# A change to a kernel

A Trainium2 kernel in raw Bass. Each change is traced through the code before it is run; then its result is given, and at the end why.

## The inputs

From the reference program:

~~~python
kernel_name = 'mk_flamingo_gated_d1_seqx_r2_b094e6'
~~~

The reference program's inputs, by name, type and shape:

~~~text
x: float32 [2, 1024, 2048]
ctx_4096: float32 [2, 2048, 2048]
g_xattn: float32 [1]
g_ffn: float32 [1]
L0_xattn_x1_scale: float32 [1]
L0_xattn_x1_zp: float32 [1]
L0_xattn_x2_scale: float32 [1]
L0_xattn_x2_zp: float32 [1]
L0_ffn_W_up: float32 [2048, 2048]
L0_ffn_gate_w: float32 [4, 2048]
L0_ffn_expert_bias: float32 [4]
L0_ffn_lora_A: float32 [4, 8, 2048]
L0_ffn_lora_B: float32 [4, 2048, 8]
~~~

## The kernel

This version passes the check below. Parts that the changes do not touch are left out, as marked.

~~~python
import concourse.bass as bass
from concourse import mybir
from contextlib import ExitStack
F32, BF16, F16, I32 = mybir.dt.float32, mybir.dt.bfloat16, mybir.dt.float16, mybir.dt.int32
ALU = mybir.AluOpType
ACT = mybir.ActivationFunctionType
AX = mybir.AxisListType
P = 128
MAGIC = float(2 ** 23)
EPS = 1e-5
def build(nc, x, ctx, w, b_t, scal, out):
    ROWS, D = x.shape
    TILES = ROWS // P
    KT = D // P
    PER = TILES // 2
    NB = 512
    NCH = D // NB
    E, R = 4, 8
    EXT = E + E * R
    WC = D + EXT
    CUT = [0, 416, 832, 1248, 1666, WC]
    GROUP = 8
    XB = 3
    FIRST_SUM = 7
    YS = 2.0 ** 9
    WS = 2.0 ** 14
    UN = 1.0 / (YS * WS)
    x_t = x.rearrange("(t p) d -> t p d", p=P)
    c_t = ctx.rearrange("(n p) d -> n p d", p=P)
    w_t = w.rearrange("(n p) d -> n p d", p=P)
    o_t = out.rearrange("(t p) d -> t p d", p=P)
    NCTX = c_t.shape[0]
    h_t = nc.dram_tensor("h_scratch", (TILES, P, D), F32).ap()
    bst_d = nc.dram_tensor("b_stack_scratch", (P, 2 * D), BF16).ap()
    es = ExitStack()
    with es:
        def sb(name, shape, dt):
            return es.enter_context(nc.sbuf_tensor(name, shape, dt))
        def sem(name):
            return es.enter_context(nc.semaphore(name))
        ARENA = 2 * KT * WC
        SHIFT = ARENA - NCTX * D
        arena = sb("arena", [P, ARENA], F16)
        X = sb("rows", [P, XB, D], F32)
        T = sb("normed", [P, D], F32)
        HL = sb("halves", [P, 2, D], F16)
        YT = sb("rows_T", [P, 2, KT, 2, P], F16)
        S0 = sb("stage0", [P, WC], F32)
        S1 = sb("stage1", [P, WC], F32)
        q1 = HL[:, 0, :].bitcast(BF16)
        q1T = YT[:, 1].rearrange("p k h m -> p (k h m)").bitcast(BF16).rearrange(
            "p (b k m) -> p b k m", b=2, k=KT)
        S2 = YT[:, 0].rearrange("p k h m -> p (k h m)").bitcast(F32)
        stages = [S0[:, 0:D], S1[:, 0:D], S2]
        Bst = S1[:, :].bitcast(BF16)[:, 0:2 * D].rearrange("p (j n) -> p j n", j=2)
        arena_bf = arena[:, :].bitcast(BF16)
        def Q(n):
            if isinstance(n, int):
                return arena_bf[:, SHIFT + n * D:SHIFT + (n + 1) * D]
            return arena_bf[:, bass.ds(n * D + SHIFT, D)]
        def W(kt, half, a=0, b=WC):
            if isinstance(kt, int):
                return arena[:, (2 * kt + half) * WC + a:(2 * kt + half) * WC + b]
            return arena[:, bass.ds((kt * 2 + half) * WC + a, b - a)]
        tb = arena[:, ARENA - 12 * D // 1 // 2 * 2:].rearrange("p (a n) -> p a n", n=D)
        braw = arena[:, ARENA - 2 * D:].bitcast(F32)
        bres = arena[:, ARENA - 4 * D:ARENA - 2 * D].bitcast(F32)
        bA = arena_bf[:, ARENA - 6 * D:ARENA - 5 * D]
        bB = arena_bf[:, ARENA - 5 * D:ARENA - 4 * D]
        NS = 10
        sc = sb("scal", [P, NS], F32)
        dv = sb("derived", [P, 24], F32)
        idb = sb("ident_bf", [P, P], BF16)
        idh = sb("ident_h", [P, P], F16)
        d1 = sb("delta1_parts", [P, 3, P], BF16)
        bn = sb("bn", [P, 4, 6], F32)
        ln = sb("ln", [P, 12], F32)
        rsum = sb("rsum", [P, 2], F32)
        wsum = sb("wsum", [P, KT], F32)
        wp = sb("wpow", [P, KT], F32)
        wa = sb("wscale", [P, KT], F32)
        wc = sb("wback", [P, KT], F32)
        rt = sb("route", [P, 3, E], F32)
        prio = sb("prio", [P, E], F32)
        rm = sb("route_max", [P, 2], F32)
        z = sb("z", [P, 3, E * R], F32)
        zb = sb("z_stack", [P, 2, 4, E * R], BF16)
        zT = sb("z_stack_T", [P, 2, P], BF16)
        names = ("rs1 rs2 c1 c2 m1 m2 dl1 dl2 tx tf coef cd ce pm PM rPM sc2 gs dh dm ct ctb").split()
        V = {n: dv[:, i:i + 1] for i, n in enumerate(names)}
        s1, z1, s2, z2, gx, gf = (sc[:, i:i + 1] for i in range(6))
        bias_row = sc[:, 6:6 + E]
        mean, var = ln[:, 0:1], ln[:, 1:2]
        ve, sd, u, au, bu, rstd, nmr = (ln[:, i:i + 1] for i in range(2, 9))
        bank = [es.enter_context(nc.psum_tensor(f"bank{i}", [P, NB], F32)) for i in range(8)]
        TR = [bank[5][:, :], bank[6][:, :]]
        ZP = bank[7][:, 0:P].bitcast(BF16)
        ztr = ZP.rearrange("p (j m) -> p j m", j=2)
        s_scal = sem("scal_loaded"); s_braw = sem("b_loaded"); s_bst = sem("b_stack_parked")
        s_bback = sem("b_stack_loaded")
        s_x = sem("row_tile_loaded"); s_st = sem("row_tile_stored")
        s_c = [sem(f"ctx_loaded{i}") for i in range(3)]
        s_w0 = sem("w_loaded0"); s_w1 = sem("w_loaded1")
        s_id = sem("constants_made"); s_dv = sem("derived_step"); s_tanh = sem("tanh_done")
        s_pool = sem("pool_step")
        s_bn = sem("bn_done"); s_ag = sem("aggr_done"); s_ve = sem("var_eps"); s_sd = sem("sd_done")
        s_nt = sem("newton_step"); s_norm = sem("normed"); s_relu = sem("relu_done"); s_clip = sem("clipped")
        s_q1 = sem("q1_ready"); s_xp = sem("x_corrected"); s_rs = sem("row_term")
        s_tr = sem("transposed"); s_ev = sem("transposes_out")
        s_mm = sem("chunk_done"); s_epi = sem("chunk_out")
        s_cr = sem("ctx_relu"); s_cc = sem("ctx_clipped"); s_q2 = sem("ctx_ready")
        s_sum = sem("w_abs_sum"); s_wp = sem("w_pow"); s_wa = sem("w_scale"); s_hi = sem("w_high")
        s_lo = sem("w_ready"); s_fr = sem("ctx_tile_free")
        s_pm = sem("pow_max"); s_PM = sem("pow_max_all"); s_sc = sem("scales_ready")
        s_yh = sem("y_high"); s_yl = sem("y_low"); s_yt = sem("yT_group"); s_ye = sem("yT_out")
        s_m2 = sem("chunk2_done"); s_dl = sem("delta_done"); s_rt = sem("route_step"); s_zs = sem("z_stack_ready")
        s_zt = sem("z_transposed"); s_ze = sem("zT_ready"); s_e2 = sem("chunk2_out")
        block = es.enter_context(nc.Block())
        def Xt(t):
            return X[:, t % XB, :]
        def Xc(t, a, b):
            if isinstance(t, int):
                return X[:, t % XB, a:b]
            return X[:, t % XB, a:b]
        @block.sync
        def _(sp):
            def row(t, src):
                if not isinstance(t, int) or t >= XB:
                    sp.wait_ge(s_st, 16 * (t - XB + 1))
                if not isinstance(t, int) or t >= 1:
                    sp.wait_ge(s_x, 16 * t)
                sp.dma_start(Xt(t), src).then_inc(s_x, 16)
            def ctx_tile(n, i):
                if not isinstance(n, int) or n >= 3:
                    sp.wait_ge(s_q2, n - 2)
                sp.dma_start(stages[i], c_t[n]).then_inc(s_c[i], 16)
            def load_w(buf, n):
                sp.dma_start(buf[:, :], w_t[n]).then_inc(s_w0 if buf is S0 else s_w1, 16)
            sp.dma_start(sc[:, :], scal).then_inc(s_scal, 16)
            row(0, x_t[0])
            for i in range(3):
# ... lines 142 to 155 left out
            ctx_tile(31, 1)
            sp.wait_ge(s_q2, 31)
            load_w(S0, FIRST_SUM)
            row(7, x_t[7])
            with sp.Fori(0, 2) as g:
                for i in range(4):
                    if i == 0:
                        sp.wait_ge(s_q2, NCTX)
                    sp.wait_ge(s_sum, 4 * g + max(i, 1))
                    load_w(S0 if i % 2 else S1, g * 4 + i + FIRST_SUM + 1)
                row(g + 8, x_t[g + 8])
            sp.wait_ge(s_sum, 8)
            load_w(S1, 0)
            row(10, x_t[10])
            with sp.Fori(1, 6) as j:
                sp.wait_ge(s_lo, j)
                load_w(S1, j)
                row(j + 10, x_t[j + 10])
            sp.wait_ge(s_lo, 6)
            load_w(S1, 6)
            row(TILES, h_t[0])
            for n in range(FIRST_SUM, KT):
                sp.wait_ge(s_sum, 9)
                if n > FIRST_SUM:
                    sp.wait_ge(s_lo, n - 1)
                load_w(S0 if n % 2 else S1, n)
                if n == FIRST_SUM:
                    row(TILES + 1, h_t[1])
            sp.wait_ge(s_lo, 15)
            sp.wait_ge(s_bst, 16)
            sp.dma_start(Bst.rearrange("p j n -> p (j n)"), bst_d).then_inc(s_bback, 16)
            with sp.Fori(2, TILES) as s:
                row(s + TILES, h_t[s])
        @block.gpsimd
        def _(pool):
            for qd in range(4):
                pool.dma_start(braw[32 * qd:32 * qd + 32, :], b_t).then_inc(s_braw, 16)
            for m in (idb, idh):
                nc.gpsimd.memset(m[:, :], 0.0).then_inc(s_pool, 1)
            for e in range(E):
                nc.gpsimd.memset(prio[:, e:e + 1], float(E - e)).then_inc(s_id, 1)
            nc.gpsimd.memset(d1[:, :, :], 0.0).then_inc(s_id, 1)
            pool.wait_ge(s_pool, 2)
            for m in (idb, idh):
                nc.gpsimd.affine_select(out=m[:, :], in_=m[:, :], compare_op=ALU.not_equal, fill=1.0, base=0,
                                        pattern=[[-1, P]], channel_multiplier=1).then_inc(s_id, 1)
            pool.wait_ge(s_braw, 64)
            nc.gpsimd.tensor_copy(bA, braw).then_inc(s_pool, 1)
            pool.wait_ge(s_pool, 3)
            nc.gpsimd.tensor_tensor(bres, braw, bA, ALU.subtract).then_inc(s_pool, 1)
            pool.wait_ge(s_pool, 4)
            nc.gpsimd.tensor_copy(bB, bres).then_inc(s_pool, 1)
            pool.wait_ge(s_pool, 5)
            nc.gpsimd.tensor_tensor(bres, bres, bB, ALU.subtract).then_inc(s_pool, 1)
            pool.wait_ge(s_pool, 6)
            nc.gpsimd.tensor_copy(bA[32:64, :], bB[32:64, :]).then_inc(s_pool, 1)
            nc.gpsimd.tensor_copy(bA[96:128, :], bB[96:128, :]).then_inc(s_pool, 1)
            nc.gpsimd.tensor_copy(bB[0:32, :], bres[0:32, :]).then_inc(s_pool, 1)
            nc.gpsimd.tensor_copy(bB[64:96, :], bres[64:96, :]).then_inc(s_pool, 1)
            pool.wait_ge(s_pool, 8)
            nc.gpsimd.tensor_copy(bB[32:64, :], braw[32:64, :]).then_inc(s_pool, 1)
            pool.wait_ge(s_pool, 11)
            pool.dma_start(bst_d[:, 0:D], bA).then_inc(s_bst, 8 * 2)
            pool.wait_ge(s_bst, 16)
            pool.dma_start(bst_d[:, D:2 * D], bB).then_inc(s_bst, 16)
            pool.wait_ge(s_pm, 1)
            nc.gpsimd.partition_all_reduce(V["PM"], V["pm"], P, bass.bass_isa.ReduceOp.max).then_inc(s_PM, 1)
            pool.wait_ge(s_bst, 32)
        @block.scalar
        def _(act):
            A = nc.scalar.activation
            def sqrt(t):
                act.wait_ge(s_ve, t + 1)
                A(sd, ve, ACT.Sqrt).then_inc(s_sd, 1)
            def relu(t):
                act.wait_ge(s_norm, t + 1)
                A(T[:, :], T[:, :], ACT.Relu, bias=z1, scale=V["rs1"]).then_inc(s_relu, 1)
            def quant(t):
                act.wait_ge(s_clip, t + 1)
                if not isinstance(t, int) or t >= 1:
                    act.wait_ge(s_tr, 2 * t)
                    act.wait_ge(s_xp, t)
# ... lines 238 to 245 left out
            def store(t, dst):
                act.wait_ge(s_epi, NCH * (t + 1))
                if not isinstance(t, int) or t >= 1:
                    act.wait_ge(s_st, 16 * t)
                act.dma_start(dst, Xt(t)).then_inc(s_st, 16)
            def store2(s):
                act.wait_ge(s_e2, 5 * (s + 1))
                act.wait_ge(s_st, 16 * (s + TILES))
                act.dma_start(o_t[s], Xt(s + TILES)).then_inc(s_st, 16)
            def evac(t, g, par):
                act.wait_ge(s_tr, 2 * t + g + 1)
                if not isinstance(t, int) or t >= 2:
                    act.wait_ge(s_mm, NCH * (t - 1))
                A(q1T[:, par, GROUP * g:GROUP * (g + 1), :].rearrange("p k m -> p (k m)"),
                  TR[g].bitcast(BF16), ACT.Copy).then_inc(s_ev, 1)
            def ctx_relu(n, i, count):
                act.wait_ge(s_c[i], 16 * (count + 1))
                A(stages[i], stages[i], ACT.Relu, bias=z2, scale=V["rs2"]).then_inc(s_cr, 1)
            def abs_sum(n, buf, count, dst):
                act.wait_ge(s_w0 if buf is S0 else s_w1, 16 * count)
                A(dst, buf[:, :], ACT.Abs, accum_out=wsum[:, n:n + 1] if isinstance(n, int)
                  else wsum[:, bass.ds(n, 1)]).then_inc(s_sum, 1)
            def w_high(n, buf):
                act.wait_ge(s_wa, n + 1)
                A(W(n, 0), buf[:, :], ACT.Identity, scale=wa[:, n:n + 1] if isinstance(n, int)
                  else wa[:, bass.ds(n, 1)]).then_inc(s_hi, 1)
            def y_high(s):
                act.wait_ge(s_norm, s + TILES + 1)
                if isinstance(s, int) and s == 0:
                    act.wait_ge(s_tr, 2 * TILES)
                else:
                    act.wait_ge(s_yt, 4 * s)
                    act.wait_ge(s_yl, s)
                A(HL[:, 0, :], Xt(s + TILES), ACT.Identity, bias=nmr, scale=rstd).then_inc(s_yh, 1)
            def z_out(s):
                act.wait_ge(s_zt, s + 1)
                if not isinstance(s, int) or s >= 1:
                    act.wait_ge(s_dl, 5 * s)
                A(zT[:, :, :].rearrange("p j m -> p (j m)"), ZP, ACT.Copy).then_inc(s_ze, 1)
            act.wait_ge(s_scal, 16)
            A(V["tx"], gx, ACT.Tanh).then_inc(s_tanh, 1)
            A(V["tf"], gf, ACT.Tanh).then_inc(s_tanh, 1)
            flag2 = act.alloc_register("delta2_bits")
            act.wait_ge(s_id, 8 + E)
            act.reg_load(flag2, V["dl2"][0:1, :].bitcast(I32))
            sqrt(0); relu(0)
            ctx_relu(0, 0, 0)
            quant(0)
            for i in (1, 2):
                ctx_relu(i, i, 0)
            for g in range(2):
                evac(0, g, 0)
            with act.Fori(1, 3) as g:
                for i in range(3):
                    ctx_relu(g * 3 + i, i, g)
# ... lines 301 to 309 left out
            def period(j, par, extra_early, extra_late):
                sqrt(j + 1); relu(j + 1)
                extra_early()
                quant(j + 1)
                store(j - 1, h_t[j - 1])
                extra_late()
                for g in range(2):
                    evac(j + 1, g, par)
# ... lines 318 to 328 left out
            def slot_sum(n):
                act.wait_ge(s_mm, NCH * PER)
                abs_sum(n, S1, n + 5, arena[:, n * 2 * WC:(n + 1) * 2 * WC].bitcast(F32) if isinstance(n, int)
                        else arena[:, bass.ds(n * (2 * WC), 2 * WC)].bitcast(F32))
# ... lines 333 to 337 left out
            def slot(n):
                buf = S0 if n % 2 else S1
                act.wait_ge(s_w0 if n % 2 else s_w1, 16 * ((n - 7) // 2 + 6) if n % 2 else 16 * ((n - 8) // 2 + 12))
                need = -(-((n + 1) * 2 * WC - SHIFT) // D) - KT
                if need >= KT:
                    act.wait_ge(s_mm, NCH * TILES)
                elif need > 0:
                    act.wait_ge(s_fr, need)
                w_high(n, buf)
# ... lines 347 to 367 left out
        def _(dve):
            v = nc.vector
            steps = [0]
            def step(ins):
                steps[0] += 1
                ins.then_inc(s_dv, 1)
                dve.wait_ge(s_dv, steps[0])
            dve.wait_ge(s_scal, 16)
            step(v.reciprocal(V["rs1"], s1))
            step(v.reciprocal(V["rs2"], s2))
            for zz, c, m, dl in ((z1, "c1", "m1", "dl1"), (z2, "c2", "m2", "dl2")):
                step(v.tensor_scalar(V[c], zz, 0.0, 255.0, ALU.max, ALU.min))
                step(v.tensor_scalar(V[c], V[c], MAGIC, -MAGIC, ALU.add, ALU.add))
                step(v.tensor_scalar(V[m], V[c], -1.0, -MAGIC, ALU.mult, ALU.add))
                step(v.tensor_tensor(V[dl], zz, V[c], ALU.subtract))
            dve.wait_ge(s_tanh, 2)
            step(v.tensor_tensor(V["coef"], s1, s2, ALU.mult))
            step(v.tensor_tensor(V["coef"], V["coef"], V["tx"], ALU.mult))
            step(v.tensor_scalar(V["cd"], V["coef"], V["dl2"], -1.0, ALU.mult, ALU.mult))
            step(v.tensor_scalar(V["ce"], V["cd"], V["dl1"], -float(D), ALU.mult, ALU.mult))
            dve.wait_ge(s_id, 3 + E)
            step(v.tensor_scalar(V["ct"], V["dl1"], -1.0, None, ALU.mult))
            for i in range(3):
                step(v.tensor_scalar(d1[:, i, :], d1[:, i, :], V["ct"], None, ALU.add))
                if i < 2:
                    step(v.tensor_tensor(V["ct"], V["ct"], d1[:, i, 0:1], ALU.subtract))
            v.tensor_scalar(V["dh"], V["ct"], 1.0, None, ALU.mult).then_inc(s_id, 5)
            def stats(t, scaled):
                dve.wait_ge(s_x, 16 * (t + 1))
                for i in range(4):
                    v.bn_stats(bn[:, i, :], Xc(t, i * 512, (i + 1) * 512)).then_inc(s_bn, 1)
                if scaled and not (isinstance(t, int) and t == TILES):
                    dve.wait_ge(s_yh, t - TILES)
                dve.wait_ge(s_bn, 4 * (t + 1))
                v.memset(ln[:, 9:10], 0.0)
                v.bn_aggr(ln[:, 0:2], bn[:, :, :].rearrange("p a b -> p (a b)")).then_inc(s_ag, 1)
                dve.wait_ge(s_ag, t + 1)
                v.tensor_scalar(ve, var, EPS, None, ALU.add).then_inc(s_ve, 1)
                dve.wait_ge(s_sd, t + 1)
                k = 5 if scaled else 4
                base = 5 * (t - TILES) + 4 * TILES if scaled else 4 * t
                v.reciprocal(u, sd).then_inc(s_nt, 1)
                dve.wait_ge(s_nt, base + 1)
                v.scalar_tensor_tensor(out=au, in0=u, scalar=u, in1=ve, op0=ALU.mult, op1=ALU.mult).then_inc(s_nt, 1)
                dve.wait_ge(s_nt, base + 2)
                f = YS if scaled else 1.0
                v.tensor_scalar(bu, au, -0.5 * f, 1.5 * f, ALU.mult, ALU.add).then_inc(s_nt, 1)
                dve.wait_ge(s_nt, base + 3)
                v.tensor_tensor(rstd, u, bu, ALU.mult).then_inc(s_nt, 1)
                dve.wait_ge(s_nt, base + 4)
                if scaled:
                    v.scalar_tensor_tensor(out=nmr, in0=mean, scalar=-1.0, in1=rstd, op0=ALU.mult,
                                           op1=ALU.mult).then_inc(s_nt, 1)
                    dve.wait_ge(s_nt, base + 5)
                    if isinstance(t, int) and t == TILES:
                        dve.wait_ge(s_q1, TILES)
                    else:
                        dve.wait_ge(s_yl, t - TILES)
                elif not isinstance(t, int) or t >= 1:
                    dve.wait_ge(s_q1, t)
                v.tensor_scalar(T[:, :], Xt(t), mean, rstd, ALU.subtract, ALU.mult).then_inc(s_norm, 1)
            def clip(t):
                dve.wait_ge(s_relu, t + 1)
                v.tensor_scalar(T[:, :], T[:, :], 255.0, MAGIC, ALU.min, ALU.add).then_inc(s_clip, 1)
            def epi(t):
                dve.wait_ge(s_xp, t + 1)
                for n in range(NCH):
                    dve.wait_ge(s_mm, NCH * t + n + 1)
                    xs = Xc(t, n * NB, (n + 1) * NB)
                    v.scalar_tensor_tensor(out=xs, in0=bank[n][:, :], scalar=V["coef"], in1=xs,
                                           op0=ALU.mult, op1=ALU.add).then_inc(s_epi, 1)
            def ctx_quant(n, i):
                dve.wait_ge(s_cr, n + 1)
                v.tensor_scalar(stages[i], stages[i], 255.0, MAGIC, ALU.min, ALU.add).then_inc(s_cc, 1)
                dve.wait_ge(s_cc, n + 1)
                v.tensor_scalar(Q(n), stages[i], V["m2"], None, ALU.add).then_inc(s_q2, 1)
            def powers(a, b, sums, count):
                dve.wait_ge(s_sum, sums)
# ... lines 446 to 449 left out
                dve.wait_ge(s_wp, count * 4 + 1)
                v.tensor_scalar(pc.bitcast(I32), pc.bitcast(I32), 0x7F800000, None, ALU.bitwise_and).then_inc(s_wp, 1)
                dve.wait_ge(s_wp, count * 4 + 2)
                v.reciprocal(ac, pc).then_inc(s_wp, 1)
                dve.wait_ge(s_wp, count * 4 + 3)
                v.tensor_scalar(ac, ac, WS, None, ALU.mult).then_inc(s_wp, 1)
                dve.wait_ge(s_wp, count * 4 + 4)
            def w_low(n, buf):
                dve.wait_ge(s_hi, n + 1)
                v.scalar_tensor_tensor(out=W(n, 1), in0=buf[:, :],
                                       scalar=wa[:, n:n + 1] if isinstance(n, int) else wa[:, bass.ds(n, 1)],
                                       in1=W(n, 0), op0=ALU.mult, op1=ALU.subtract).then_inc(s_lo, 1)
            def y_low(s):
                dve.wait_ge(s_yh, s + 1)
                if not isinstance(s, int) or s >= 1:
                    dve.wait_ge(s_yt, 4 * s)
                v.tensor_tensor(HL[:, 1, :], T[:, :], HL[:, 0, :], ALU.subtract).then_inc(s_yl, 1)
            def yT_out(s, g, par):
                dve.wait_ge(s_yt, 4 * s + g + 1)
                src = TR[g % 2].bitcast(F16).rearrange("p (a m) -> p a m", a=4)
                dst = YT[:, par, 4 * g:4 * g + 4].rearrange("p k h m -> p k (h m)")
                back = wc[:, 4 * g:4 * g + 4].unsqueeze(2).to_broadcast([P, 4, 2 * P])
                v.tensor_tensor(dst, src, back, ALU.mult).then_inc(s_ye, 1)
            def route(s):
                base = 16 * s
                G = bank[0][:, 0:E]
                Z = bank[0][:, E:EXT]
                k = [0]
                def link(ins):
                    k[0] += 1
                    ins.then_inc(s_rt, 1)
                    dve.wait_ge(s_rt, base + k[0])
                dve.wait_ge(s_m2, 5 * s + 1)
                link(v.scalar_tensor_tensor(out=rt[:, 0, :], in0=G, scalar=V["sc2"], in1=bias_row,
                                            op0=ALU.mult, op1=ALU.add))
                link(v.tensor_reduce(rm[:, 0:1], rt[:, 0, :], AX.X, ALU.max))
                link(v.scalar_tensor_tensor(out=rt[:, 1, :], in0=rt[:, 0, :], scalar=rm[:, 0:1], in1=prio[:, :],
                                            op0=ALU.is_ge, op1=ALU.mult))
                link(v.tensor_reduce(rm[:, 1:2], rt[:, 1, :], AX.X, ALU.max))
                link(v.tensor_scalar(rt[:, 2, :], rt[:, 1, :], rm[:, 1:2], None, ALU.is_equal))
                z0 = z[:, 0, :]
                link(v.tensor_tensor(z0.rearrange("p (e r) -> p e r", e=E), Z.rearrange("p (e r) -> p e r", e=E),
                                     rt[:, 2, :].unsqueeze(2).to_broadcast([P, E, R]), ALU.mult))
                if not isinstance(s, int) or s >= 1:
                    dve.wait_ge(s_zt, s)
                link(v.tensor_copy(zb[:, 0, 0, :], z0))
                link(v.tensor_tensor(z[:, 1, :], z0, zb[:, 0, 0, :], ALU.subtract))
                link(v.tensor_copy(zb[:, 0, 2, :], z[:, 1, :]))
                link(v.tensor_tensor(z[:, 2, :], z[:, 1, :], zb[:, 0, 2, :], ALU.subtract))
                link(v.tensor_copy(zb[:, 0, 1, :], zb[:, 0, 0, :]))
                link(v.tensor_copy(zb[:, 0, 3, :], zb[:, 0, 2, :]))
                link(v.tensor_copy(zb[:, 1, 0, :], zb[:, 0, 0, :]))
                link(v.tensor_copy(zb[:, 1, 1, :], z[:, 2, :]))
                link(v.tensor_copy(zb[:, 1, 2, :], zb[:, 0, 2, :]))
                link(v.tensor_copy(zb[:, 1, 3, :], z[:, 2, :]))
                assert k[0] == 16
                dve.sem_inc(s_zs, 1)
            def epi2(s, c):
                a, b = max(CUT[c], EXT), CUT[c + 1]
                dve.wait_ge(s_dl, 5 * s + c + 1)
                xs = Xc(s + TILES, a - EXT, b - EXT)
                v.scalar_tensor_tensor(out=xs, in0=bank[c][:, a - CUT[c]:b - CUT[c]], scalar=V["gs"], in1=xs,
                                       op0=ALU.mult, op1=ALU.add).then_inc(s_e2, 1)
            stats(0, False)
            clip(0)
            for i in range(3):
                ctx_quant(i, i)
            with dve.Fori(1, 3) as g:
                for i in range(3):
                    ctx_quant(g * 3 + i, i)
            stats(1, False)
            for i in range(3):
                if i == 1:
                    clip(1)
                ctx_quant(9 + i, i)
            dve.wait_ge(s_bst, 32)
            with dve.Fori(4, 6) as g:
                for i in range(3):
                    ctx_quant(g * 3 + i, i)
            def period(j, extra):
                stats(j + 1, False)
                epi(j - 1)
                clip(j + 1)
                extra()
            with dve.Fori(1, 5) as j:
                period(j, lambda: [ctx_quant(j * 3 + 15 + i, i) for i in range(3)])
            period(5, lambda: [ctx_quant(30 + i, i) for i in range(2)])
            with dve.Fori(6, 8) as j:
                period(j, lambda: None)
            def slot(n):
                powers(n, None if not isinstance(n, int) else n + 1, n + 10, n + 1)
                dve.sem_inc(s_wa, 1)
                w_low(n, S1)
# ... lines 543 to 556 left out
            for g in range(4):
                if g == 2:
                    w_low(7, S0)
                yT_out(0, g, 0)
            w_low(8, S1)
            w_low(9, S0)
            epi(15)
            for n in range(10, KT):
                w_low(n, S0 if n % 2 else S1)
            stats(17, True)
            y_low(1)
            route(0)
            dve.wait_ge(s_mm, NCH * TILES)
            for g in range(4):
                yT_out(1, g, 1)
            for c in range(5):
                epi2(0, c)
            def tile2(s, par):
                route(s)
                stats(s + TILES + 1, True)
                y_low(s + 1)
                for c in range(3):
                    epi2(s, c)
                for g in range(4):
                    if g == 2:
                        epi2(s, 3)
                    yT_out(s + 1, g, par)
                epi2(s, 4)
# ... lines 585 to 591 left out
        def _(pe):
            mmul = nc.tensor.matmul
            def transposes(t):
                pe.wait_ge(s_q1, t + 1)
                for g in range(2):
                    if not isinstance(t, int) or t >= 1:
                        pe.wait_ge(s_ev, 2 * t - 1 + g)
                    for i in range(GROUP):
                        k = GROUP * g + i
                        mm = nc.tensor.transpose(TR[g].bitcast(BF16)[:, i * P:(i + 1) * P],
                                                 q1[:, k * P:(k + 1) * P], idb[:, :])
                    mm.then_inc(s_tr, 1)
            def column_term(n, base):
                for i in range(3):
                    for kt in range(KT):
                        mm = mmul(bank[n][:, :], d1[:, i, :], Q(base + kt)[:, n * NB:(n + 1) * NB],
                                  start=False, stop=(i == 2 and kt == KT - 1), skip_group_check=True)
                return mm
            def free(t, n):
                if not isinstance(t, int) or t >= 1:
                    pe.wait_ge(s_epi, NCH * (t - 1) + n + 1)
            def by_chunks(t, par, base, slow, nxt):
                pe.wait_ge(s_ev, 2 * t + 2)
                for n in range(NCH):
                    free(t, n)
                    for kt in range(KT):
                        mm = mmul(bank[n][:, :], q1T[:, par, kt, :], Q(base + kt)[:, n * NB:(n + 1) * NB],
                                  start=(kt == 0), stop=(kt == KT - 1 and not slow), skip_group_check=slow)
                    if slow:
                        mm = column_term(n, base)
                    mm.then_inc(s_mm, 1)
                    if n == 2 and nxt:
                        transposes(t + 1)
            def by_depth(t, par, base, slow, at):
                pe.wait_ge(s_ev, 2 * t + 2)
                for n in range(NCH):
                    free(t, n)
                for kt in range(KT):
                    if t == 0:
                        pe.wait_ge(s_q2, kt + 1)
                    for n in range(NCH):
                        mm = mmul(bank[n][:, :], q1T[:, par, kt, :], Q(base + kt)[:, n * NB:(n + 1) * NB],
                                  start=(kt == 0), stop=(kt == KT - 1 and not slow), skip_group_check=slow)
                        if kt == KT - 1 and not slow:
                            mm.then_inc(s_mm, 1)
                    if t == TILES - 1 and not slow and kt < KT - 1:
                        freed(kt, mm)
                    at(kt)
                if slow:
                    for n in range(NCH):
                        column_term(n, base).then_inc(s_mm, 1)
                    if t == TILES - 1:
                        pe.sem_inc(s_fr, KT)
            def freed(kt, mm):
                mm.then_inc(s_fr, 1)
            def stage1(slow):
                by_depth(0, 0, 0, slow, lambda kt: transposes(1) if kt == 14 else None)
                by_chunks(1, 1, 0, slow, True)
# ... lines 650 to 659 left out
            def y_transposes(s, g):
                if g == 0:
                    pe.wait_ge(s_yl, s + 1)
                if isinstance(s, int) and s == 0 and g < 2:
                    pe.wait_ge(s_ev, 2 * TILES)
                else:
                    pe.wait_ge(s_ye, 4 * s + g - 1)
                for i in range(8):
                    k, h = 4 * g + i // 2, i % 2
                    mm = nc.tensor.transpose(TR[g % 2].bitcast(F16)[:, i * P:(i + 1) * P],
                                             HL[:, h, k * P:(k + 1) * P], idh[:, :])
                mm.then_inc(s_yt, 1)
            def products(c, kts, par, first, wait_w=False):
                a, b = CUT[c], CUT[c + 1]
                for kt in kts:
                    for yh, wh in ((0, 0), (0, 1), (1, 0)):
                        mm = mmul(bank[c][:, 0:b - a], YT[:, par, kt, yh, :], W(kt, wh, a, b),
                                  start=(first and kt == kts[0] and yh == 0 and wh == 0), stop=False,
                                  skip_group_check=True)
                return mm
            def lora(c):
                a, b = max(CUT[c], EXT), CUT[c + 1]
                for j in range(2):
                    mm = mmul(bank[c][:, a - CUT[c]:b - CUT[c]], zT[:, j, :], Bst[:, j, a - EXT:b - EXT],
                              start=False, stop=(j == 1), skip_group_check=True)
                mm.then_inc(s_dl, 1)
            def z_transposes(s):
                pe.wait_ge(s_zs, s + 1)
                if not isinstance(s, int) or s >= 1:
                    pe.wait_ge(s_ze, s)
                for j in range(2):
                    mm = nc.tensor.transpose(ztr[:, j, :], zb[:, j, :, :].rearrange("p a b -> p (a b)"), idb[:, :])
                mm.then_inc(s_zt, 1)
            def free2(s, c):
                pe.wait_ge(s_e2, 5 * (s - 1) + c + 1)
            def tile2(s, par, nxt):
                pe.wait_ge(s_ye, 4 * s + 4)
                for c in range(3):
                    free2(s, c)
                    products(c, range(KT), par, True).then_inc(s_m2, 1)
                    if c == 1:
                        z_transposes(s)
                pe.wait_ge(s_ze, s + 1)
                for c in range(3):
                    lora(c)
                if nxt:
                    y_transposes(s + 1, 0)
                    y_transposes(s + 1, 1)
                free2(s, 3)
                products(3, range(KT), par, True).then_inc(s_m2, 1)
                lora(3)
                if nxt:
                    y_transposes(s + 1, 2)
                    y_transposes(s + 1, 3)
                free2(s, 4)
                products(4, range(KT), par, True).then_inc(s_m2, 1)
                lora(4)
            flag1 = pe.alloc_register("delta1_bits")
            pe.wait_ge(s_id, 8 + E)
            pe.reg_load(flag1, V["dl1"][0:1, :].bitcast(I32))
            transposes(0)
            with pe.If_ne(flag1, 0):
                stage1(True)
            with pe.Else():
                stage1(False)
            LATE = 11
            pe.wait_ge(s_ye, 4)
# ... lines 727 to 732 left out
            for c in range(5):
                products(c, range(LATE, KT), 0, False).then_inc(s_m2, 1)
                if c == 1:
                    y_transposes(1, 0)
                    y_transposes(1, 1)
                if c == 3:
                    y_transposes(1, 2)
                    y_transposes(1, 3)
            z_transposes(0)
            pe.wait_ge(s_ze, 1)
            pe.wait_ge(s_bback, 16)
            for c in range(5):
                lora(c)
            with pe.Fori(0, TILES // 2 - 1) as i2:
                for o in range(2):
                    tile2(i2 * 2 + (1 + o), 1 - o, True)
            tile2(TILES - 1, 1, False)
def kernel(x, ctx_4096, g_xattn, g_ffn, L0_xattn_x1_scale, L0_xattn_x1_zp, L0_xattn_x2_scale, L0_xattn_x2_zp,
           L0_ffn_W_up, L0_ffn_gate_w, L0_ffn_expert_bias, L0_ffn_lora_A, L0_ffn_lora_B):
    import numpy as np
    import concourse.bacc as bacc
    from concourse.bass_utils import run_bass_kernel_spmd
    a = lambda v: np.asarray(v)
    B, S, D = x.shape
    E, R = L0_ffn_lora_A.shape[:2]
    arrays = {
        "x": a(x).reshape(B * S, D),
        "ctx": a(ctx_4096).reshape(-1, D),
        "w": np.ascontiguousarray(np.concatenate(
            [a(L0_ffn_gate_w), a(L0_ffn_lora_A).reshape(E * R, D), a(L0_ffn_W_up)], axis=0).T),
        "b_t": np.ascontiguousarray(a(L0_ffn_lora_B).transpose(0, 2, 1).reshape(E * R, D)),
        "scal": np.ascontiguousarray(np.tile(np.concatenate([a(v).reshape(-1) for v in (
            L0_xattn_x1_scale, L0_xattn_x1_zp, L0_xattn_x2_scale, L0_xattn_x2_zp, g_xattn, g_ffn,
            L0_ffn_expert_bias)])[None, :], (P, 1))),
    }
    nc = bacc.Bacc("TRN2", target_bir_lowering=False, num_devices=1)
    aps = {n: nc.dram_tensor(f"in_{n}", v.shape, mybir.dt.from_np(v.dtype), kind="ExternalInput").ap()
           for n, v in arrays.items()}
    out = nc.dram_tensor("out_0", (B * S, D), F32, kind="ExternalOutput").ap()
    build(nc, **aps, out=out)
    r = run_bass_kernel_spmd(nc, [{f"in_{n}": v for n, v in arrays.items()}], core_ids=[0])
    return r.results[0]["out_0"].reshape(B, S, D)
~~~

## The check

Each version is built for the chip and then run in the instruction-level simulator with its race detector on. The run must end, and the outputs must be finite and agree with the reference within bounds. A version can fail by a data race, a semaphore race, a deadlock, NaN or inf, wrong values, a read of memory that it has not written, or a refusal by the build. The simulator fills memory that was never written with NaN and refuses most reads of bytes that still belong to an earlier tile.

## Change 1, to the kernel above

~~~diff
--- before.py
+++ after.py
@@ -2,12 +2,15 @@
 from concourse import mybir
 from contextlib import ExitStack
 F32, BF16, F16, I32 = mybir.dt.float32, mybir.dt.bfloat16, mybir.dt.float16, mybir.dt.int32
+F32R = mybir.dt.float32r
 ALU = mybir.AluOpType
 ACT = mybir.ActivationFunctionType
 AX = mybir.AxisListType
 P = 128
 MAGIC = float(2 ** 23)
 EPS = 1e-5
+HIGH = -1024
+LINKS = 9
 def build(nc, x, ctx, w, b_t, scal, out):
     ROWS, D = x.shape
     TILES = ROWS // P
@@ -31,7 +34,6 @@
     o_t = out.rearrange("(t p) d -> t p d", p=P)
     NCTX = c_t.shape[0]
     h_t = nc.dram_tensor("h_scratch", (TILES, P, D), F32).ap()
-    bst_d = nc.dram_tensor("b_stack_scratch", (P, 2 * D), BF16).ap()
     es = ExitStack()
     with es:
         def sb(name, shape, dt):
@@ -46,13 +48,16 @@
         HL = sb("halves", [P, 2, D], F16)
         YT = sb("rows_T", [P, 2, KT, 2, P], F16)
         S0 = sb("stage0", [P, WC], F32)
-        S1 = sb("stage1", [P, WC], F32)
+        ZR = 3 * E * R
+        with nc.sbuf_tensor("stage1", [P, WC], F32) as S1:
+            pass
+        Bst = sb("b_stack", [P, WC], F32R)[0:ZR, 0:D]
         q1 = HL[:, 0, :].bitcast(BF16)
         q1T = YT[:, 1].rearrange("p k h m -> p (k h m)").bitcast(BF16).rearrange(
             "p (b k m) -> p b k m", b=2, k=KT)
         S2 = YT[:, 0].rearrange("p k h m -> p (k h m)").bitcast(F32)
         stages = [S0[:, 0:D], S1[:, 0:D], S2]
-        Bst = S1[:, :].bitcast(BF16)[:, 0:2 * D].rearrange("p (j n) -> p j n", j=2)
+        Braw = S1[0:ZR, 0:D]
         arena_bf = arena[:, :].bitcast(BF16)
         def Q(n):
             if isinstance(n, int):
@@ -62,16 +67,12 @@
             if isinstance(kt, int):
                 return arena[:, (2 * kt + half) * WC + a:(2 * kt + half) * WC + b]
             return arena[:, bass.ds((kt * 2 + half) * WC + a, b - a)]
-        tb = arena[:, ARENA - 12 * D // 1 // 2 * 2:].rearrange("p (a n) -> p a n", n=D)
-        braw = arena[:, ARENA - 2 * D:].bitcast(F32)
-        bres = arena[:, ARENA - 4 * D:ARENA - 2 * D].bitcast(F32)
-        bA = arena_bf[:, ARENA - 6 * D:ARENA - 5 * D]
-        bB = arena_bf[:, ARENA - 5 * D:ARENA - 4 * D]
         NS = 10
         sc = sb("scal", [P, NS], F32)
         dv = sb("derived", [P, 24], F32)
         idb = sb("ident_bf", [P, P], BF16)
         idh = sb("ident_h", [P, P], F16)
+        idf = sb("ident_f", [P, P], F32)
         d1 = sb("delta1_parts", [P, 3, P], BF16)
         bn = sb("bn", [P, 4, 6], F32)
         ln = sb("ln", [P, 12], F32)
@@ -83,9 +84,9 @@
         rt = sb("route", [P, 3, E], F32)
         prio = sb("prio", [P, E], F32)
         rm = sb("route_max", [P, 2], F32)
-        z = sb("z", [P, 3, E * R], F32)
-        zb = sb("z_stack", [P, 2, 4, E * R], BF16)
-        zT = sb("z_stack_T", [P, 2, P], BF16)
+        z0 = sb("z", [P, E * R], F32)
+        zb = sb("z_stack", [P, 3, E * R], F32)
+        zT = sb("z_stack_T", [ZR, P], F32)
         names = ("rs1 rs2 c1 c2 m1 m2 dl1 dl2 tx tf coef cd ce pm PM rPM sc2 gs dh dm ct ctb").split()
         V = {n: dv[:, i:i + 1] for i, n in enumerate(names)}
         s1, z1, s2, z2, gx, gf = (sc[:, i:i + 1] for i in range(6))
@@ -94,10 +95,9 @@
         ve, sd, u, au, bu, rstd, nmr = (ln[:, i:i + 1] for i in range(2, 9))
         bank = [es.enter_context(nc.psum_tensor(f"bank{i}", [P, NB], F32)) for i in range(8)]
         TR = [bank[5][:, :], bank[6][:, :]]
-        ZP = bank[7][:, 0:P].bitcast(BF16)
-        ztr = ZP.rearrange("p (j m) -> p j m", j=2)
-        s_scal = sem("scal_loaded"); s_braw = sem("b_loaded"); s_bst = sem("b_stack_parked")
-        s_bback = sem("b_stack_loaded")
+        ZP = bank[7][0:ZR, 0:P]
+        s_scal = sem("scal_loaded"); s_braw = sem("b_loaded"); s_bhi = sem("b_high")
+        s_bst = sem("b_stack_ready")
         s_x = sem("row_tile_loaded"); s_st = sem("row_tile_stored")
         s_c = [sem(f"ctx_loaded{i}") for i in range(3)]
         s_w0 = sem("w_loaded0"); s_w1 = sem("w_loaded1")
@@ -182,45 +182,22 @@
                 if n == FIRST_SUM:
                     row(TILES + 1, h_t[1])
             sp.wait_ge(s_lo, 15)
-            sp.wait_ge(s_bst, 16)
-            sp.dma_start(Bst.rearrange("p j n -> p (j n)"), bst_d).then_inc(s_bback, 16)
+            sp.dma_start(Braw, b_t).then_inc(s_braw, 16)
             with sp.Fori(2, TILES) as s:
                 row(s + TILES, h_t[s])
         @block.gpsimd
         def _(pool):
-            for qd in range(4):
-                pool.dma_start(braw[32 * qd:32 * qd + 32, :], b_t).then_inc(s_braw, 16)
-            for m in (idb, idh):
+            for m in (idb, idh, idf):
                 nc.gpsimd.memset(m[:, :], 0.0).then_inc(s_pool, 1)
             for e in range(E):
                 nc.gpsimd.memset(prio[:, e:e + 1], float(E - e)).then_inc(s_id, 1)
             nc.gpsimd.memset(d1[:, :, :], 0.0).then_inc(s_id, 1)
-            pool.wait_ge(s_pool, 2)
-            for m in (idb, idh):
+            pool.wait_ge(s_pool, 3)
+            for m in (idb, idh, idf):
                 nc.gpsimd.affine_select(out=m[:, :], in_=m[:, :], compare_op=ALU.not_equal, fill=1.0, base=0,
                                         pattern=[[-1, P]], channel_multiplier=1).then_inc(s_id, 1)
-            pool.wait_ge(s_braw, 64)
-            nc.gpsimd.tensor_copy(bA, braw).then_inc(s_pool, 1)
-            pool.wait_ge(s_pool, 3)
-            nc.gpsimd.tensor_tensor(bres, braw, bA, ALU.subtract).then_inc(s_pool, 1)
-            pool.wait_ge(s_pool, 4)
-            nc.gpsimd.tensor_copy(bB, bres).then_inc(s_pool, 1)
-            pool.wait_ge(s_pool, 5)
-            nc.gpsimd.tensor_tensor(bres, bres, bB, ALU.subtract).then_inc(s_pool, 1)
-            pool.wait_ge(s_pool, 6)
-            nc.gpsimd.tensor_copy(bA[32:64, :], bB[32:64, :]).then_inc(s_pool, 1)
-            nc.gpsimd.tensor_copy(bA[96:128, :], bB[96:128, :]).then_inc(s_pool, 1)
-            nc.gpsimd.tensor_copy(bB[0:32, :], bres[0:32, :]).then_inc(s_pool, 1)
-            nc.gpsimd.tensor_copy(bB[64:96, :], bres[64:96, :]).then_inc(s_pool, 1)
-            pool.wait_ge(s_pool, 8)
-            nc.gpsimd.tensor_copy(bB[32:64, :], braw[32:64, :]).then_inc(s_pool, 1)
-            pool.wait_ge(s_pool, 11)
-            pool.dma_start(bst_d[:, 0:D], bA).then_inc(s_bst, 8 * 2)
-            pool.wait_ge(s_bst, 16)
-            pool.dma_start(bst_d[:, D:2 * D], bB).then_inc(s_bst, 16)
             pool.wait_ge(s_pm, 1)
             nc.gpsimd.partition_all_reduce(V["PM"], V["pm"], P, bass.bass_isa.ReduceOp.max).then_inc(s_PM, 1)
-            pool.wait_ge(s_bst, 32)
         @block.scalar
         def _(act):
             A = nc.scalar.activation
@@ -281,12 +258,12 @@
                 act.wait_ge(s_zt, s + 1)
                 if not isinstance(s, int) or s >= 1:
                     act.wait_ge(s_dl, 5 * s)
-                A(zT[:, :, :].rearrange("p j m -> p (j m)"), ZP, ACT.Copy).then_inc(s_ze, 1)
+                A(zT[:, :].bitcast(F32R), ZP, ACT.Copy).then_inc(s_ze, 1)
             act.wait_ge(s_scal, 16)
             A(V["tx"], gx, ACT.Tanh).then_inc(s_tanh, 1)
             A(V["tf"], gf, ACT.Tanh).then_inc(s_tanh, 1)
             flag2 = act.alloc_register("delta2_bits")
-            act.wait_ge(s_id, 8 + E)
+            act.wait_ge(s_id, 9 + E)
             act.reg_load(flag2, V["dl2"][0:1, :].bitcast(I32))
             sqrt(0); relu(0)
             ctx_relu(0, 0, 0)
@@ -385,7 +362,7 @@
             step(v.tensor_tensor(V["coef"], V["coef"], V["tx"], ALU.mult))
             step(v.tensor_scalar(V["cd"], V["coef"], V["dl2"], -1.0, ALU.mult, ALU.mult))
             step(v.tensor_scalar(V["ce"], V["cd"], V["dl1"], -float(D), ALU.mult, ALU.mult))
-            dve.wait_ge(s_id, 3 + E)
+            dve.wait_ge(s_id, 4 + E)
             step(v.tensor_scalar(V["ct"], V["dl1"], -1.0, None, ALU.mult))
             for i in range(3):
                 step(v.tensor_scalar(d1[:, i, :], d1[:, i, :], V["ct"], None, ALU.add))
@@ -471,7 +448,7 @@
                 back = wc[:, 4 * g:4 * g + 4].unsqueeze(2).to_broadcast([P, 4, 2 * P])
                 v.tensor_tensor(dst, src, back, ALU.mult).then_inc(s_ye, 1)
             def route(s):
-                base = 16 * s
+                base = LINKS * s
                 G = bank[0][:, 0:E]
                 Z = bank[0][:, E:EXT]
                 k = [0]
@@ -487,23 +464,24 @@
                                             op0=ALU.is_ge, op1=ALU.mult))
                 link(v.tensor_reduce(rm[:, 1:2], rt[:, 1, :], AX.X, ALU.max))
                 link(v.tensor_scalar(rt[:, 2, :], rt[:, 1, :], rm[:, 1:2], None, ALU.is_equal))
-                z0 = z[:, 0, :]
-                link(v.tensor_tensor(z0.rearrange("p (e r) -> p e r", e=E), Z.rearrange("p (e r) -> p e r", e=E),
+                link(v.tensor_tensor(z0[:, :].rearrange("p (e r) -> p e r", e=E), Z.rearrange("p (e r) -> p e r", e=E),
                                      rt[:, 2, :].unsqueeze(2).to_broadcast([P, E, R]), ALU.mult))
                 if not isinstance(s, int) or s >= 1:
                     dve.wait_ge(s_zt, s)
-                link(v.tensor_copy(zb[:, 0, 0, :], z0))
-                link(v.tensor_tensor(z[:, 1, :], z0, zb[:, 0, 0, :], ALU.subtract))
-                link(v.tensor_copy(zb[:, 0, 2, :], z[:, 1, :]))
-                link(v.tensor_tensor(z[:, 2, :], z[:, 1, :], zb[:, 0, 2, :], ALU.subtract))
-                link(v.tensor_copy(zb[:, 0, 1, :], zb[:, 0, 0, :]))
-                link(v.tensor_copy(zb[:, 0, 3, :], zb[:, 0, 2, :]))
-                link(v.tensor_copy(zb[:, 1, 0, :], zb[:, 0, 0, :]))
-                link(v.tensor_copy(zb[:, 1, 1, :], z[:, 2, :]))
-                link(v.tensor_copy(zb[:, 1, 2, :], zb[:, 0, 2, :]))
-                link(v.tensor_copy(zb[:, 1, 3, :], z[:, 2, :]))
-                assert k[0] == 16
+                for i in (0, 2):
+                    link(v.tensor_scalar(zb[:, i, :].bitcast(I32), z0[:, :].bitcast(I32), HIGH, None,
+                                         ALU.bitwise_and))
+                link(v.tensor_tensor(zb[:, 1, :], z0[:, :], zb[:, 0, :], ALU.subtract))
+                assert k[0] == LINKS
                 dve.sem_inc(s_zs, 1)
+            def b_stack():
+                dve.wait_ge(s_braw, 16)
+                v.tensor_scalar(T[0:ZR, :].bitcast(I32), Braw.bitcast(I32), HIGH, None,
+                                ALU.bitwise_and).then_inc(s_bhi, 1)
+                dve.wait_ge(s_bhi, 1)
+                v.tensor_copy(Bst[0:64, :], T[0:64, :]).then_inc(s_bst, 1)
+                v.tensor_tensor(Bst[64:ZR, :], Braw[64:ZR, :], T[64:ZR, :],
+                                ALU.subtract).then_inc(s_bst, 1)
             def epi2(s, c):
                 a, b = max(CUT[c], EXT), CUT[c + 1]
                 dve.wait_ge(s_dl, 5 * s + c + 1)
@@ -522,7 +500,6 @@
                 if i == 1:
                     clip(1)
                 ctx_quant(9 + i, i)
-            dve.wait_ge(s_bst, 32)
             with dve.Fori(4, 6) as g:
                 for i in range(3):
                     ctx_quant(g * 3 + i, i)
@@ -565,6 +542,7 @@
                 w_low(n, S0 if n % 2 else S1)
             stats(17, True)
             y_low(1)
+            b_stack()
             route(0)
             dve.wait_ge(s_mm, NCH * TILES)
             for g in range(4):
@@ -679,17 +657,13 @@
                 return mm
             def lora(c):
                 a, b = max(CUT[c], EXT), CUT[c + 1]
-                for j in range(2):
-                    mm = mmul(bank[c][:, a - CUT[c]:b - CUT[c]], zT[:, j, :], Bst[:, j, a - EXT:b - EXT],
-                              start=False, stop=(j == 1), skip_group_check=True)
-                mm.then_inc(s_dl, 1)
+                mmul(bank[c][:, a - CUT[c]:b - CUT[c]], zT[:, :].bitcast(F32R), Bst[:, a - EXT:b - EXT],
+                     start=False, stop=True, skip_group_check=True).then_inc(s_dl, 1)
             def z_transposes(s):
                 pe.wait_ge(s_zs, s + 1)
                 if not isinstance(s, int) or s >= 1:
                     pe.wait_ge(s_ze, s)
-                for j in range(2):
-                    mm = nc.tensor.transpose(ztr[:, j, :], zb[:, j, :, :].rearrange("p a b -> p (a b)"), idb[:, :])
-                mm.then_inc(s_zt, 1)
+                nc.tensor.transpose(ZP, zb[:, :, :].rearrange("p a b -> p (a b)"), idf[:, :]).then_inc(s_zt, 1)
             def free2(s, c):
                 pe.wait_ge(s_e2, 5 * (s - 1) + c + 1)
             def tile2(s, par, nxt):
@@ -715,7 +689,7 @@
                 products(4, range(KT), par, True).then_inc(s_m2, 1)
                 lora(4)
             flag1 = pe.alloc_register("delta1_bits")
-            pe.wait_ge(s_id, 8 + E)
+            pe.wait_ge(s_id, 9 + E)
             pe.reg_load(flag1, V["dl1"][0:1, :].bitcast(I32))
             transposes(0)
             with pe.If_ne(flag1, 0):
@@ -740,7 +714,7 @@
                     y_transposes(1, 3)
             z_transposes(0)
             pe.wait_ge(s_ze, 1)
-            pe.wait_ge(s_bback, 16)
+            pe.wait_ge(s_bst, 2)
             for c in range(5):
                 lora(c)
             with pe.Fori(0, TILES // 2 - 1) as i2:
@@ -760,7 +734,7 @@
         "ctx": a(ctx_4096).reshape(-1, D),
         "w": np.ascontiguousarray(np.concatenate(
             [a(L0_ffn_gate_w), a(L0_ffn_lora_A).reshape(E * R, D), a(L0_ffn_W_up)], axis=0).T),
-        "b_t": np.ascontiguousarray(a(L0_ffn_lora_B).transpose(0, 2, 1).reshape(E * R, D)),
+        "b_t": np.ascontiguousarray(np.tile(a(L0_ffn_lora_B).transpose(0, 2, 1).reshape(E * R, D), (3, 1))),
         "scal": np.ascontiguousarray(np.tile(np.concatenate([a(v).reshape(-1) for v in (
             L0_xattn_x1_scale, L0_xattn_x1_zp, L0_xattn_x2_scale, L0_xattn_x2_zp, g_xattn, g_ffn,
             L0_ffn_expert_bias)])[None, :], (P, 1))),
~~~

### Trace

1. Hunks in order.
- Constants: `F32R`, `HIGH = -1024`, `LINKS = 9`.
- `bst_d` is removed.
- `stage1` is allocated and released, then `b_stack` (F32R) is allocated. `Braw` and `Bst` are 96-row views of S1 and of the new tensor.
- The arena views `tb`, `braw`, `bres`, `bA`, `bB` are removed. `idf` is added.
- `z0`, `zb` and `zT` are reshaped. `ZP` becomes F32 [96,128] in bank 7.
- Semaphores: `s_bhi` is added, `s_bst` is redefined, `s_bback` is removed.
- SP loads `Braw`. The Pool split work is removed. `s_id` and `s_pool` counts move by one.
- `z_out` writes F32R. `route` has 9 links. `b_stack()` is new.
- `lora` and `z_transposes` use one instruction each. PE waits `s_bst` 2. `b_t` is tiled three times.

2. Addresses. S1 and `b_stack` both have [P, 2084] four-byte elements, 8336 bytes. Nothing is allocated between the release and `sb("b_stack", ...)`, so a scoped allocator gives both the same offset. S0 was allocated earlier and stays live. Is the aliasing harmful? Until the last W tile, every access in that area names S1. `Bst` is first touched in `b_stack()`. If the offsets differed, `Bst` would still be fully written before its reads, but S1 would overlap something else. Equal offsets are the expected result.

3. Space, in bytes per partition: arena 2·16·2084·2 = 133376; rows 24576; T 8192; HL 8192; YT 16384; S0 8336; S1 area 8336. The sum is 207392. Small tensors: scal 40, derived 96, identities 256+256+512, d1 768, bn 96, ln 48, rsum 8, four 64-byte rows 256, rt/prio/rm 72, z 128, zb 384, zT 512, which is 3432. The total is 210824, against about 208 KiB = 212992 by the Trainium skill's SBUF page. It fits, with room for padding.

4. Constants and counts. Pool increments `s_pool` three times and then waits 3. `s_id` receives E memsets, one for d1 and three `affine_select`, which is E+4. DVE waits `4 + E`, so all of them are required before d1 is rewritten. `.then_inc(s_id, 5)` on `dh` brings it to E+9, and ACT and PE wait `9 + E`. `idf` is therefore complete before any PE transpose. The counts close.

5. Removed Pool block. DVE's `dve.wait_ge(s_bst, 32)` protected the arena tail while Pool was still using it. No Pool instruction touches the arena now, so later `Q(n)` writes need no such wait. The final Pool wait and the scratch DMA go together with it. Nothing printed still names `bst_d` or `s_bback`.

6. Load into S1. `sp.wait_ge(s_lo, 15)` precedes `sp.dma_start(Braw, b_t)`. Even n uses S1, so the last user is n=14. `w_low(14)` is the 15th `s_lo` increment and it waited for `s_hi` 15, so ACT's `w_high(14)` read is finished too. n=15 uses S0. The DMA has shape [96, 2048] on both sides because of `np.tile(..., (3, 1))` on 32 rows. `s_braw` has one increment of 16 and one wait of 16, so no other DMA can fill it.

7. `b_stack()`. The DVE mask writes `T[0:96]` and increments `s_bhi`. The wait on `s_bhi` 1 precedes both reads of T. `Bst[0:64]` gets the high parts, over bytes whose Braw content was already read by the mask. `Bst[64:96]` is Braw minus T in place, elementwise with the same order and start, and all operands start at partition 64. The two-input quadrant hazard of the Trainium skill's VectorE page does not arise. Output rows 0:64 and 64:96 do not overlap.

8. Is T free? `y_low(1)` reads T immediately before, on DVE. `y_high` reads `Xt(s + TILES)`, not T, so ACT is not a reader here. `b_stack` has no `s_yl` 2 wait, while `stats` waits on `s_yl` before its own T write. Could the mask overwrite T early? This is a same-engine write after read. The VectorE page describes an in-order engine where an unheld next operation can start earlier; its measured failure is a read after write, where the reader sees old data. For write after read, the mask's first output would have to pass the preceding instruction's input stream in a FIFO pipeline. The page does not state that the completion order is safe for the detector. This remains the residual risk. No cross-engine reader makes it worse.

9. The next T write is in `stats(18)`. The `b_stack` reads of T are finished by then: PE waits `s_bst` 2 before `lora`, and DVE's `epi2(0, c)` waits `s_dl`. That closes it.

10. Route. There are six links through z0, then two masks and one subtraction, which is 9 = `LINKS`. Bases are 0, 9, 18, and 135 for s=15. Before the zb writes, `s_zt` ≥ s protects against the previous transpose read. `zb[:, 1]` reads `zb[:, 0]` after its link has waited. `dve.sem_inc(s_zs, 1)` follows a completed link.

11. Arithmetic. The zb slots are high, low, high. The B rows are high, high, low. The contraction gives zh·Bh + zl·Bh + zh·Bl, and only zl·Bl is dropped. -1024 as a 32-bit pattern is 0xFFFFFC00, which clears ten low bits. The existing code already uses an integer immediate with I32 operands, and the skill's raw-bit section says such an immediate is a raw 32-bit pattern. Does fp32r keep the 14 significant bits of the high part? The Trainium skill does not say how many it keeps. A loss of a couple of bits there would cost around 2^-12 relative on the LoRA term only, while low parts fit in ten or so bits.

12. PE and PSUM legality. The transpose input is F32 [128,96], `idf` is F32 [128,128], and the output is F32 [96,128] in one bank, using 512 bytes per partition. ACT copies `ZP[0:96]` to zT as F32R after `s_zt`. `lora` has stationary [96,128] and moving [96, 380], 416, 416, 418 and 418, all below 512 and even. Every zT write is typed F32R. `Bst` is a tensor of its own type whose DVE writers produce F32R, while the plain fp32 DMA writer goes through S1. That is the arrangement a check on rounded operands would want. `start=False` continues the group opened by `products`.

13. Semaphore order and deadlock. `z_out(s)` waits `s_zt` s+1 and, for s ≥ 1, `s_dl` 5s, so zT is not replaced under the preceding loras. For tile 0, SP needs `s_lo` 15. DVE runs through `w_low(15)` before `b_stack`, so the load is reachable. DVE then waits `s_m2` 1 in `route(0)`, and PE emits it before any `s_bst` wait. PE's `z_transposes(0)` needs `s_zs`, reached after `route(0)`. For s=1, `tile2` waits `s_ye` 8, which DVE produces with `yT_out(1, g, 1)` before its `epi2(0, c)`. `s_ze` 1 is awaited before transpose 1 overwrites bank 7. At s=15 the same pattern ends at `s_dl` 80. No cycle appears.

14. Weighing. No certain fault is found. The riskiest new access is the T write in `b_stack()`: its reads are closed by `dve.wait_ge(s_bhi, 1)`, while the earlier `y_low(1)` read is ordered only by DVE's in-order stream. Smaller risks are the use of a released S1 handle and fp32r precision. The forecast is that the version passes, with a data race as the main alternative.

Verdict before the run: it passes the check (chance of passing: 72 in 100).

### Result

The version failed with a data race.

~~~text
RaceCondition: Single-core race (core 0)
WRITE(normed) without proper synchronization with prior op READ(normed) which is DVE instruction #442, but this WRITE is only synchronized with DVE instructions through #441.
Prior Instruction I-1960 : DVE TensorTensor wait:S[yT_group]>=4 out=[dt.float16@halves_set+2048:[[4096, 128], [1, 2048]]] in=[dt.float32@normed_set:[[2048, 128], [1, 2048]], dt.float16@halves_set:[[4096, 128], [1, 2048]]] op=AluOpType.subtract  update:S[y_low]++1
Current Instruction I-1962 : DVE TensorScalarPtr wait:S[b_loaded]>=16 out=[dt.int32@normed_set:[[2048, 96], [1, 2048]]] in=[dt.int32@stage1_set:[[2084, 96], [1, 2048]], -1024] op0=AluOpType.bitwise_and reverse0=False op1=AluOpType.bypass reverse1=False apply_transpose=False is_tensor_scalar_addr=False is_scalar_tensor_tensor=False is_tensor_tensor_scan=False negate_second_output=False  update:S[b_high]++1
~~~

## Trying a fix

Step 8 found this fault: instruction I-1960 is `y_low(1)` reading T (`normed`), #442, and I-1962 is the first mask of `b_stack()`, synchronized only through #441. Its sole wait is `b_loaded` 16. It must also wait for `y_low` count 2.

~~~diff
--- before.py
+++ after.py
@@ -476,4 +476,5 @@
                 dve.sem_inc(s_zs, 1)
             def b_stack():
+                dve.wait_ge(s_yl, 2)
                 dve.wait_ge(s_braw, 16)
                 v.tensor_scalar(T[0:ZR, :].bitcast(I32), Braw.bitcast(I32), HIGH, None,
~~~

`y_low(0)` and `y_low(1)` raise `s_yl` to exactly 2 before `b_stack()`, so the wait orders the reported read before the mask. The next increment, from `y_low(2)`, comes later in DVE order. No space or count changes, and no deadlock arises, since `y_low(1)` does not depend on the mask. The later write of T is ordered through `s_bst`, `lora` and `s_dl`. What remains is the untested float32r path and its precision. Chance of passing: 82 in 100.

The patched version passed the check.

The pass confirms that the wait for count 2 closes the reported pair, and that the later write of T in `stats(18)` satisfies the check. It bears out the float32r path within the check's bounds; the patched version was not run on a chip. The patch cures the fault and keeps the whole change. The call of `y_low(0)` lies in the lines left out, so the exact count of 2 rests on them; the wait for `s_yl` 1 in `stats(17, True)` implies that call. The printed code shows no second place to mend.

## Why change 1 failed

The message supplies the deciding rule: on DVE, queue order alone does not order a later write after an earlier read, so the writer needs a wait or an explicit drain that covers the reader's completion. Before the change the next writer of T after `y_low(1)` was `stats(18)`, whose `dve.wait_ge(s_yl, t - TILES)` waits for 2.

Harm on a chip is unclear: the Trainium skill's VectorE page reports measured same-engine read-after-write failures, which are not this write-after-read case.

The trace in hindsight. Step 8 found the exact pair and stated that "`b_stack` has no `s_yl` 2 wait", then left it open on the argument that DVE is a FIFO. What was assumed is that in-order issue might serve as completion order. The VectorE page calls the gap after an operation no data-visibility fence. The printed `stats` also waits on a semaphore that DVE itself raises before it reuses T, which shows the order that the kernel keeps; before the mask, DVE had waited on `s_yl` only to 1, in `stats(17, True)`.

Step 14 ranked the pair as the riskiest access and still forecast a pass. Step 9's chain through `s_bst`, PE and `s_dl` holds, and the patched version passed with no direct wait on `s_bst` in `stats`. The byte total of 210824, the 9 links and the chunk widths recount correctly.

To carry over. When a change inserts a new writer of a shared scratch buffer between an existing reader and its next guarded writer on DVE, check that a wait or an explicit drain orders the new writer after that reader's completion, directly or through a chain of semaphores over other engines, since this checker does not take queue order for it.
